# A change to a kernel

A Trainium2 kernel in raw Bass. Each change is traced through the code before it is run; then its result is given, and at the end why.

## The inputs

The reference program's inputs, by name, type and shape:

~~~text
x: float32 [128, 32, 128]
itok_B_0_15: int32 [128]
itok_B_0_8: int32 [128]
L0_cond_weights: float32 [16, 128, 128]
L0_cond_b: float32 [16, 128]
L0_ffn_w_router: float32 [16, 128]
L0_ffn_gate_up_proj: float32 [16, 128, 512]
L0_ffn_down_proj: float32 [16, 256, 128]
L0_ffn_w_gate: float32 [256, 128]
L0_ffn_w_up: float32 [256, 128]
L0_ffn_w_down: float32 [128, 256]
L1_cond_W1: float32 [10, 128, 32]
L1_cond_b1: float32 [10, 32]
L1_cond_W2: float32 [10, 32, 128]
L1_cond_b2: float32 [10, 128]
L1_cond_gamma: float32 [10, 128]
L1_cond_beta: float32 [10, 128]
L1_ffn_router_w: float32 [128, 8]
L1_ffn_w1: float32 [8, 128, 512]
L1_ffn_b1: float32 [8, 512]
L1_ffn_w2: float32 [8, 512, 128]
L1_ffn_b2: float32 [8, 128]
L1_ffn_sw1: float32 [128, 512]
L1_ffn_sb1: float32 [512]
L1_ffn_sw2: float32 [512, 128]
L1_ffn_sb2: float32 [128]
~~~

## The kernel

This version passes the check below. Parts that the changes do not touch are left out, as marked.

~~~python
import concourse.bass as bass
from concourse import mybir
from contextlib import ExitStack
def adaln_moe_two_layers(
    nc: bass.Bass,
    x: bass.AP,
    subj: bass.AP,
    lang: bass.AP,
    c0_w: bass.AP,
    c0_b: bass.AP,
    f0_router: bass.AP,
    f0_gate_up: bass.AP,
    f0_down: bass.AP,
    f0_sh_gate: bass.AP,
    f0_sh_up: bass.AP,
    f0_sh_down: bass.AP,
    c1_w1: bass.AP,
    c1_b1: bass.AP,
    c1_w2: bass.AP,
    c1_b2: bass.AP,
    c1_gamma: bass.AP,
    c1_beta: bass.AP,
# ... lines 23 to 32 left out
):
# ... lines 34 to 37 left out
    ALU = mybir.AluOpType
    ACT = mybir.ActivationFunctionType
    AX = mybir.AxisListType
    ds = bass.ds
    P = 128
    T, H = x.shape
    B = subj.shape[1]
    S = T // B
    NSUB = c0_w.shape[0]
    E0, _, F0x2 = f0_gate_up.shape
    F0 = F0x2 // 2
    C0 = F0 // P
    NLANG = c1_b2.shape[0]
    A = c1_w1.shape[1] // NLANG
    E1, _, F1 = f1_w1.shape
    C1 = F1 // P
    TOP_K = 2
    CAP = min(max(4, -(-TOP_K * 5 * T // (4 * E1))), T)
    SHARED_SCALE = 0.1
    LN_EPS = 1e-5
    BIG = 2.0 ** 120
    TINY = 1.1920929e-07
    FLOOR = -87.0
    NT = T // P
    G = 4
    NG = NT // G
    GB = G * P // S
    GP = G * P
    QB = P // S
    NLATE = 2
    NBLK = NT + E0 - 1
    NBLKP = -(-NBLK // 4) * 4
    U = 2
    UP = U * P
    GPE = CAP // UP
    NQ = E1 * GPE
    ROW = H + 2
    FAR = 65536
    DROP = 16384
    HID = NLANG * A
    NCH = -(-HID // P)
    TAIL = HID - (NCH - 1) * P
    LASTK = TAIL + NLANG
    KROWS = [P] * (NCH - 1) + [LASTK]
    assert CAP % UP == 0 and TAIL % 32 == 0 and NG % 2 == 0 and E1 % 2 == 0 and GPE % 2 == 1
    rows0 = nc.dram_tensor("rows0", (NBLKP * P, ROW), fp32).ap()
    back0 = nc.dram_tensor("back0", (T, H), fp32).ap()
    rows1 = nc.dram_tensor("rows1", (E1 * CAP, ROW), fp32).ap()
    back1 = nc.dram_tensor("back1", (TOP_K * T, H), fp32).ap()
    back1b = nc.dram_tensor("back1b", (T, H), fp32).ap()
# ... lines 88 to 95 left out
    with ctx:
        def sb(name, shape, dt=fp32):
            return ctx.enter_context(nc.sbuf_tensor(name, shape, dt))
        def sem(name):
            return ctx.enter_context(nc.semaphore(name))
# ... lines 101 to 103 left out
        with ExitStack() as layer0:
            def sb0(name, shape, dt=fp32):
                return layer0.enter_context(nc.sbuf_tensor(name, shape, dt))
            c0w = sb0("c0w", [P, NSUB * H])
            w_dn = sb0("w_dn", [P, E0 * C0 * H])
            w_guh = sb0("w_guh", [P, E0 * F0x2], fp32r)
            with nc.sbuf_tensor("w_raw", [P, E0 * F0x2], fp32) as w_raw:
                pass
            w_gul = sb0("w_gul", [P, E0 * F0x2], fp32r)
        assert 2 * (NCH * P + F1) <= NSUB * H
        a_w1h = sb("a_w1h", [P, NCH * P], fp32r)
        a_w1l = sb("a_w1l", [P, NCH * P], fp32r)
# ... lines 116 to 123 left out
        w2r = [sb(f"w2r{k}", [P, C1, H]) for k in range(2)]
        assert NG == 8 and F1 == G * H
        lastY = [b[:, :, :] for b in y0g + nrm] + [b[:, :].rearrange("p (i h) -> p i h", h=H) for b in w1r]
        NX = GPE
# ... lines 128 to 131 left out
        used = (2 * NG + 4 + 2) * GP + 10 * F1 + 2 * NX * ROW + 4 * H + 4 * GP + 2 * NCH * P
        sb("spare", [P, NSUB * H + E0 * (C0 * H + 2 * F0x2) - used])
        shg = sb("shg", [P, F0])
        shu = sb("shu", [P, F0])
        shd = sb("shd", [P, C0, H])
        rt0 = sb("rt0", [P, E0])
# ... lines 138 to 154 left out
        act0, act1 = (a[:, C0:C1, :].rearrange("p c t -> p (c t)") for a in act)
        assert 4 * H + 2 * F0 <= (C1 - C0) * GP
        blk_y = [act0[:, s * H:(s + 1) * H] for s in range(4)]
        blk_i = [sb(f"blk_i{s}", [P, 1], i32) for s in range(8)]
        blk_xh = [sb(f"blk_xh{k}", [P, P], fp32r) for k in range(2)]
        blk_xl = [sb(f"blk_xl{k}", [P, P], fp32r) for k in range(2)]
        blk_s = [act0[:, 4 * H + k * F0:4 * H + (k + 1) * F0] for k in range(2)]
        blk_a = [act1[:, k * F0:(k + 1) * F0] for k in range(2)]
        blk_aT = [act1[:, (2 + k) * F0:(3 + k) * F0] for k in range(2)]
        grp_i = [sb(f"grp_i{k}", [P, U], i32) for k in range(NX)]
        zrow = sb("zrow", [P, 1032])
# ... lines 166 to 182 left out
        RT = NT // 4
        assert RT % G == 0
        W = NT * E0
        assert W == NT * TOP_K * E1 and W == 512
        lg = sb("lg", [P, W])
        t1 = sb("t1", [P, W])
# ... lines 189 to 193 left out
        before = sb("before", [P, E1], bf16)
        keep = sb("keep", [P, W])
        NR = NT // RT
        KQ = E0 * RT
# ... lines 198 to 212 left out
        ones_f = sb("ones_f", [P, E0])
        assert E0 * RT == KQ and 2 * E0 * NR + 8 * E0 + 2 * KQ == W
        startE = t2[:, 0:NR * E0]
        stepE = t2[:, NR * E0:2 * NR * E0]
# ... lines 217 to 228 left out
        PS = [ctx.enter_context(nc.psum_tensor(f"PS{i}", [P, 512], fp32)) for i in range(8)]
# ... lines 230 to 234 left out
        g_ld = [sem(f"g_ld{r}") for r in range(E0 // 2)]
        g_hi = sem("g_hi")
        g_lo = sem("g_lo")
        e_xl = sem("e_xl")
        ld_dn = sem("ld_dn")
# ... lines 240 to 311 left out
        codes1 = sem("codes1")
        sc1 = [[sem(f"sc1_{k}{h}") for h in range(2)] for k in range(2)]
        s_sp = sem("s_sp")
        s_gu = sem("s_gu")
# ... lines 316 to 341 left out
        def at(ap, i):
            return ap[i] if isinstance(i, int) else ap[ds(i, 1)].squeeze(0)
        def residual(ops, eng, n):
            eng.wait_ge(y0_ld[n % 4], 16 * (n // 4 + 1))
            a = acc[:, n * G:(n + 1) * G, :]
            ops.tensor_tensor(a, a, y0g[n % 4][:, :, :], ALU.add).then_inc(x1_done, 1)
# ... lines 348 to 350 left out
        last_groups = [(i0 + n) // G - 1 for i0, n in zip(first_tiles, round_tiles)]
        assert RT == 2 * G and NG == 8
        def round_of(a, r):
            i0 = first_tiles[r]
            quarter = a[:, i0 // RT * RT * E1:(i0 // RT + 1) * RT * E1].rearrange("p (e i) -> p e i", i=RT)
            return quarter[:, :, i0 % RT:i0 % RT + round_tiles[r]]
        def split_rounds(n):
            return range(max(n - 3, 0) * (E0 // 2) // (NG - 2), max(n - 2, 0) * (E0 // 2) // (NG - 2))
        def tile(buf, i):
            return buf[:, i * P:(i + 1) * P]
        @block.sync
        def _(sp):
# ... lines 363 to 380 left out
            for r in range(E0 // 2):
                sp.dma_start(w_raw[:, r * 2 * F0x2:(r + 1) * 2 * F0x2].rearrange("p (e f) -> p e f", e=2),
                             f0_gate_up[2 * r:2 * r + 2].rearrange("e p f -> p e f")).then_inc(g_ld[r], 16)
            sp.dma_start(w_dn[:, :].rearrange("p (e c h) -> p e c h", e=E0, c=C0),
# ... lines 385 to 404 left out
            def load_block(j, s, first=False):
                if not first:
                    sp.wait_ge(e_ac, j - 3)
                sp.dma_start(blk_x[s][:, :], at(rows0_b, j)).then_inc(bx_ld[s], 16)
# ... lines 409 to 424 left out
            def load_weights(e, k, split=None):
                if split is not None:
                    sp.wait_ge(w_sp, split)
                sp.dma_start(w1r[k][:, :], at(f1_w1, e)).then_inc(w_ld[k], 16)
            def load_rest(e, k, free_at=None):
                if free_at is not None:
                    sp.wait_ge(q_oc, free_at)
                sp.dma_start(w2r[k][:, :, :], at(f1_w2, e).rearrange("(c p) h -> p c h", p=P)).then_inc(wb_ld[k], 16)
                sp.dma_start(b1r[k][:, :], at(f1_b1, e)).then_inc(wb_ld[k], 16)
                sp.dma_start(b2r[k][:, :], f1_b2[ds(e, 1), :].partition_broadcast(P)).then_inc(wb_ld[k], 16)
            def load_group(m, k, first=False):
                if not first:
                    sp.wait_ge(q_xt, m - (NX - 1))
                    sp.wait_ge(q_ix, m - (NX - 1))
                sp.dma_start(grp_x[k][:, :, :], at(rows1_q, m)).then_inc(gx_ld[k], 16)
# ... lines 440 to 442 left out
            for k in range(TOP_K):
                for h in range(2):
                    sp.wait_ge(sc1[k][h], 16 * (NT // 2))
            for m in range(NX):
                load_group(m, m, first=True)
# ... lines 448 to 475 left out
        @block.gpsimd
        def _(pool):
            gp = nc.gpsimd
            gp.memset(ident[:, :], 0.0).then_inc(poolk, 1)
            pool.wait_ge(poolk, 1)
            gp.affine_select(out=ident[:, :], in_=ident[:, :], compare_op=ALU.not_equal, fill=1.0,
                             base=0, pattern=[[-1, P]], channel_multiplier=1).then_inc(poolk, 1)
            gp.memset(zrow[:, :], 0.0).then_inc(poolk, 1)
            gp.memset(tri[:, :], -1.0).then_inc(poolk, 1)
            gp.memset(ones_b[:, :], 1.0).then_inc(poolk, 1)
            gp.memset(rst1[:, :], 1.0).then_inc(poolk, 1)
            gp.memset(rstL[:, :], 1.0).then_inc(poolk, 1)
            pool.wait_ge(poolk, 7)
            gp.affine_select(out=tri[:, :], in_=tri[:, :], compare_op=ALU.is_ge, fill=0.0,
                             base=0, pattern=[[-1, P]], channel_multiplier=1).then_inc(poolk, 1)
            gp.memset(rst1[:, :].rearrange("p (e i) -> p e i", i=RT)[:, :, 0:1], 0.0).then_inc(poolk, 1)
            gp.memset(rstL[:, :].rearrange("p (e i) -> p e i", i=NT)[:, :, 0:1], 0.0).then_inc(poolk, 1)
            gp.iota(rowI[:, :], pattern=[[1, 1]], base=0, channel_multiplier=1).then_inc(poolk, 1)
            gp.iota(codes[:, :], pattern=[[-P, NT]], base=FAR, channel_multiplier=-1,
                    allow_small_or_imprecise_dtypes=True).then_inc(poolk, 1)
            gp.iota(revE[:, :], pattern=[[-1, E0]], base=E0, channel_multiplier=0,
                    allow_small_or_imprecise_dtypes=True).then_inc(poolk, 1)
            gp.iota(baseE[:, :], pattern=[[CAP, E1]], base=-DROP, channel_multiplier=0,
                    allow_small_or_imprecise_dtypes=True).then_inc(poolk, 1)
            gp.iota(colL[:, 0:HID], pattern=[[1, NLANG], [0, A]], base=0, channel_multiplier=0,
                    allow_small_or_imprecise_dtypes=True).then_inc(poolk, 1)
            gp.iota(colL[:, HID:NCH * P], pattern=[[1, NCH * P - HID]], base=0, channel_multiplier=0,
                    allow_small_or_imprecise_dtypes=True).then_inc(poolk, 1)
            gp.memset(ones_f[:, :], 1.0).then_inc(poolk, 1)
            gp.memset(epsc[:, :], LN_EPS).then_inc(poolk, 1)
            pool.wait_ge(poolk, 18)
            gp.tensor_copy(disp[:, :, H:H + 1], codes[:, :].unsqueeze(2)).then_inc(codes0, 1)
            pool.wait_ge(zero0, 16 * (NBLKP // 4))
            pool.wait_ge(codes0, 1)
            for t in range(NT):
                if t % RT == 0:
                    pool.wait_ge(slots0, t // RT + 1)
                    pool.wait_ge(scored, t // RT + 1)
                    pool.wait_ge(tok_done, (t + RT) // G)
                gp.indirect_dma_start(rows0, bass.IndirectOffsetOnAxis(ap=slot[:, 0, t:t + 1], axis=0),
                                      disp[:, t, :], None, bounds_check=NBLKP * P - 1,
                                      oob_is_err=False).then_inc(sc0[t // G % 2], 16)
            last_token = pool.to_reg(T - 1)
            with pool.Fori(0, NBLKP // 8) as it:
                for c in range(8):
                    s = c % 4
                    pool.wait_ge(e_oc, it * 8 + (c + 1))
                    pool.sem_inc(pool_turn)
                    gp.indirect_dma_start(back0, bass.IndirectOffsetOnAxis(ap=blk_i[c][:, 0:1], axis=0),
                                          blk_y[s][:, :], None, bounds_check=last_token,
                                          oob_is_err=False).then_inc(by_st[s], 16)
            pool.wait_ge(acc0, NG - NLATE)
            pool.wait_ge(x1_done, 2)
            for n in range(2, NG):
                pool.wait_ge(acc0, n + 1)
                residual(gp, pool, n)
            pool.wait_ge(zero1, 16 * (E1 * CAP // (4 * P) + TOP_K * T // (8 * P)))
            HT = NT // 2
            for k in range(TOP_K):
                for t in range(NT):
                    if k == 0 and t in first_tiles:
                        r = first_tiles.index(t)
                        pool.wait_ge(slots1, r + 1)
                        pool.wait_ge(b_tk, (t + round_tiles[r]) // G)
                    if k == 1 and t == 0:
                        pool.wait_ge(slots1, NR1 + 1)
                    gp.indirect_dma_start(rows1, bass.IndirectOffsetOnAxis(ap=slot[:, k, t:t + 1], axis=0),
                                          disp[:, t, :], None, bounds_check=E1 * CAP - 1,
                                          oob_is_err=False).then_inc(sc1[k][t // HT], 16)
                    if (k, t) in ((0, NT - 8), (1, HT - 8)):
                        h = k
                        pool.wait_ge(sc1[0][h], 16 * HT)
                        half = slice(h * HT, (h + 1) * HT)
                        gp.tensor_scalar(disp[:, half, H:H + 1], codes[:, half].unsqueeze(2), float(-T), None,
                                         ALU.add).then_inc(codes1, 1)
                        pool.wait_ge(codes1, h + 1)
            last_row = pool.to_reg(TOP_K * T - 1)
            def scatter(q, v, back, last):
                k = v % 2
                pool.wait_ge(q_oc, q + 1)
                pool.sem_inc(pool_turn)
                for u in range(U):
                    gp.indirect_dma_start(back, bass.IndirectOffsetOnAxis(ap=grp_i[v % NX][:, u:u + 1], axis=0),
                                          grp_y[k][:, u, :], None, bounds_check=last,
                                          oob_is_err=False).then_inc(gy_st[k], 16)
            with pool.Fori(0, E1 // 2 - 1) as it:
                for v in range(2 * GPE):
                    scatter(it * (2 * GPE) + v, v, back1, last_row)
            pool.wait_ge(zeroB, 16 * (T // (8 * P)))
            for q in range(NQ - 2 * GPE, NQ):
                if q < NQ - GPE:
                    scatter(q, q, back1, last_row)
                else:
                    scatter(q, q, back1b, last_token)
        @block.scalar
        def _(eng):
            sc = nc.scalar
            def cp(dst, src):
                return sc.activation(dst, src, ACT.Copy)
            eng.dma_start(c0w[:, :].rearrange("p (s h) -> p s h", s=NSUB),
                          c0_w.rearrange("s p h -> p s h")).then_inc(ld_c0w, 16)
            eng.preload_act_table(ACT.Sigmoid)
            def copy_x(n):
                eng.wait_ge(pe_xt, n + 1)
                cp(xT[n % 2][:, :], PS[0][:, :]).then_inc(xT_done, 1)
            def sigmoid(r):
                eng.wait_ge(mx0, r + 1)
                sc.activation(disp[:, r * RT:(r + 1) * RT, H + 1], m1[:, r * RT:(r + 1) * RT],
                              ACT.Sigmoid).then_inc(scored, 1)
            copy_x(0)
            for n in range(NG + 1):
# ... lines 587 to 595 left out
                if n >= 1:
# ... lines 597 to 599 left out
                    for r in split_rounds(n):
                        eng.wait_ge(g_ld[r], 16)
                        for e in (2 * r, 2 * r + 1):
                            cp(w_guh[:, e * F0x2:(e + 1) * F0x2],
                               w_raw[:, e * F0x2:(e + 1) * F0x2]).then_inc(g_hi, 1)
            sigmoid(NR - 1)
            eng.preload_act_table(ACT.Silu)
            def shared0_silu(n):
                for c in range(C0):
                    eng.wait_ge(pe_gu, 2 * C0 * n + 2 * c + 1)
                    if n >= 1:
                        eng.wait_ge(act_done, C0 * (n - 1) + c + 1)
                    sc.activation(sil[:, c, :], PS[2 * c][:, :], ACT.Silu).then_inc(sil_done, 1)
            for n in range(NG - NLATE):
                shared0_silu(n)
            def copy_xT(j, k):
                eng.wait_ge(e_xt, j + 1)
                cp(blk_xh[k][:, :], PS[5 + k][:, 0:P]).then_inc(e_xc, 1)
            def silu(j, k, s):
                eng.wait_ge(e_gu, j + 1)
                sc.activation(blk_s[k][:, :], PS[k][:, 0:F0], ACT.Silu,
                              scale=blk_x[s][:, H + 1:H + 2]).then_inc(e_sl, 1)
            def copy_aT(j, k):
                eng.wait_ge(e_ta, j + 1)
                cp(blk_aT[k][:, :], PS[2 + k][:, 0:F0]).then_inc(e_at, 1)
            def act_stage(j, k, s, first=False, last=False):
                if not last:
                    copy_xT(j + 1, 1 - k)
                silu(j, k, s)
                if not first:
                    copy_aT(j - 1, 1 - k)
# ... lines 631 to 642 left out
            def copy_x1(n):
                eng.wait_ge(b_xt, n + 1)
                cp(xh[n % 2][:, :], PS[0][:, :]).then_inc(b_xc, 1)
            def copy_rows(m):
                eng.wait_ge(b_bt, m + 1)
                cp(disp[:, m * G:(m + 1) * G, 0:H],
                   PS[6][:, :].rearrange("p (i h) -> p i h", h=H)).then_inc(b_tk, 1)
            def shared1_silu(n):
                for c in range(C1):
                    eng.wait_ge(s_gu, C1 * n + c + 1)
                    eng.wait_ge(b_w2, NG)
                    if n >= 2:
                        eng.wait_ge(s_dn, n - 1)
                    sc.activation(act[n % 2][:, c, :], PS[c][:, :], ACT.Silu,
                                  bias=sb1[:, c:c + 1]).then_inc(s_sl, 1)
# ... lines 658 to 691 left out
            def q_copy(q, k):
                eng.wait_ge(q_xt, q + 1)
                cp(xh[k][:, 0:UP], PS[0][:, 0:UP]).then_inc(q_xc, 1)
            def q_silu(q, k, e, biases=None):
                if biases is not None:
                    eng.wait_ge(wb_ld[e], biases)
                for c in range(C1):
                    if c % 2 == 0:
                        eng.wait_ge(q_gu, q * (C1 // 2) + (c // 2 + 1))
                    sc.activation(act[k][:, c, 0:UP], PS[1 + k * (C1 // 2) + c // 2][:, (c % 2) * UP:(c % 2 + 1) * UP],
                                  ACT.Silu, bias=b1r[e][:, c:c + 1]).then_inc(q_sl, 1)
            def q_stage(q, b, it48=0, last=False):
                if not last:
                    q_copy(q + 1, (b + 1) % 2)
                q_silu(q, b % 2, b // GPE % 2,
                       it48 + (b // (2 * GPE) + 1) * 48 if b % GPE == 0 else None)
# ... lines 708 to 712 left out
            def scale_second(g):
                eng.wait_ge(fy_ld[g], 16 * TOP_K)
                for i in range(G):
                    ins = sc.activation(back[1][g][:, i, :], back[1][g][:, i, :], ACT.Copy,
                                        scale=wk[:, 1, g * G + i:g * G + i + 1])
                ins.then_inc(f_sc, 1)
# ... lines 719 to 731 left out
        def _(dve):
            v = nc.vector
            chain = [0]
            def link(ins):
                chain[0] += 1
                ins.then_inc(dch, 1)
                dve.wait_ge(dch, chain[0])
            def bc(ap, shape):
                return ap.to_broadcast(shape)
# ... lines 741 to 759 left out
            def first_max(vals, ne, keys, out, i0, n):
                shape = [P, n, ne]
                w3 = lambda a: a[:, i0 * ne:(i0 + n) * ne].rearrange("p (i e) -> p i e", e=ne)
                top, best = m1[:, i0:i0 + n], m3[:, i0:i0 + n]
                link(v.tensor_reduce(top, w3(vals), AX.X, ALU.max))
                link(v.tensor_tensor(w3(keys), w3(vals), bc(top.unsqueeze(2), shape), ALU.is_equal))
                link(v.tensor_tensor(w3(keys), w3(keys), bc(revE[:, E0 - ne:E0].unsqueeze(1), shape), ALU.mult))
                link(v.tensor_reduce(best, w3(keys), AX.X, ALU.max))
                link(v.tensor_tensor(out, w3(keys), bc(best.unsqueeze(2), shape), ALU.is_equal))
# ... lines 769 to 771 left out
            def own(a, r):
                return et(a[:, r * KQ:(r + 1) * KQ], RT)
            def first_expert(r):
                first_max(lg, E0, t1, own(mask, r).rearrange("p e i -> p i e"), r * RT, RT)
                v.engine_nop().then_inc(mx0, 1)
                both = slice(r * KQ, (r + 1) * KQ)
                link(v.tensor_tensor_scan(seen[:, both], rst1[:, :], mask[:, both], 0.0, ALU.mult, ALU.add))
                v.engine_nop().then_inc(mk0, 1)
            over = [P, E0, RT]
            def read_rank(r):
                dve.wait_ge(pe_rank0, r + 1)
                total, later = (page[0], page[7])[r % 2], (page[7], page[0])[r % 2]
                link(v.tensor_tensor(later, total, PS[6][:, 3 * P:3 * P + E0], ALU.add))
                link(v.tensor_tensor(et(rank, RT), et(PS[6][:, 2 * P:3 * P], RT), bc(total.unsqueeze(2), over), ALU.add))
                v.engine_nop().then_inc(rk0, 1)
            def page_slots(r):
# ... lines 788 to 794 left out
                link(v.tensor_copy(holds, padI[:, :]))
                link(v.tensor_tensor(fresh, holds, held, ALU.subtract))
                if r == 0:
                    link(v.tensor_tensor_scan(end[:, :], ones_f[:, :], fresh, 0.0, ALU.mult, ALU.add))
                else:
                    link(v.tensor_tensor_scan(gap, ones_f[:, :], fresh, 0.0, ALU.mult, ALU.add))
                    link(v.tensor_scalar(end[:, :], gap, before_end[:, E0 - 1:E0], None, ALU.add))
                link(v.tensor_tensor(at_new, end[:, :], holds, ALU.subtract))
                if r > 0:
                    link(v.tensor_tensor(gap, at_old, at_new, ALU.subtract))
                    link(v.tensor_tensor(et(older, RT), et(rank, RT), bc(held.unsqueeze(2), over), ALU.is_lt))
                    link(v.tensor_tensor(et(older, RT), et(older, RT), bc(gap.unsqueeze(2), over), ALU.mult))
# ... lines 807 to 810 left out
                v.tensor_copy(slot[:, 0, r * RT:(r + 1) * RT], slotF[:, 0, r * RT:(r + 1) * RT]).then_inc(slots0, 1)
                link(v.tensor_tensor(startE[:, r * E0:(r + 1) * E0], end[:, :], fresh, ALU.subtract))
                if r == 0:
                    link(v.tensor_copy(at_old, at_new))
                elif r < NR - 1:
                    link(v.scalar_tensor_tensor(out=gap, in0=fresh, scalar=0.0, in1=gap, op0=ALU.is_gt, op1=ALU.mult))
                    link(v.tensor_tensor(at_old, at_old, gap, ALU.subtract))
            for n in range(NG + 1):
                if n >= 1:
# ... lines 820 to 827 left out
                if n >= 3 and n % 2 == 1:
                    page_slots((n - 3) // 2)
                if n == 0:
                    dve.wait_ge(pe_tab, 1)
                    link(v.tensor_copy(c0bT[:, :], PS[6][:, 0:B]))
                    link(v.tensor_copy(gamT[:, :], PS[6][:, B:2 * B]))
                    link(v.tensor_copy(betT[:, :], PS[6][:, 2 * B:3 * B]))
                    v.engine_nop().then_inc(tab_done, 1)
                if n >= 1:
                    dve.wait_ge(pe_l, n)
                    v.tensor_copy(lg[:, m * G * E0:n * G * E0], PS[6][:, 0:G * E0]).then_inc(lg_done, 1)
                    if n * G % RT == 0:
                        dve.wait_ge(lg_done, n)
                        first_expert(n * G // RT - 1)
            def glu0(n):
                for c in range(C0):
                    dve.wait_ge(sil_done, C0 * n + c + 1)
                    dve.wait_ge(pe_gu, 2 * C0 * n + 2 * c + 2)
                    if n >= 2:
                        dve.wait_ge(pe_dn, n - 1)
                    v.tensor_tensor(act[n % 2][:, c, :], PS[2 * c + 1][:, :], sil[:, c, :],
                                    ALU.mult).then_inc(act_done, 1)
            def add0(n):
                dve.wait_ge(pe_dn, n + 1)
                a = acc[:, n * G:(n + 1) * G, :]
                v.tensor_tensor(a, a, PS[4][:, :].rearrange("p (i h) -> p i h", h=H), ALU.add).then_inc(acc0, 1)
            glu0(0)
            read_rank(NR - 1)
            page_slots(NR - 1)
            link(v.scalar_tensor_tensor(out=rank[:, 0:NR * E0], in0=startE, scalar=blkF[:, 0:1], in1=stepE,
                                        op0=ALU.is_le, op1=ALU.mult))
            v.tensor_reduce(bexpF[:, :], rank[:, 0:NR * E0], AX.X, ALU.add).then_inc(bx_rows, 1)
            def low_half(e):
                cols = slice(e * F0x2, (e + 1) * F0x2)
                dve.wait_ge(g_hi, e + 1)
                v.tensor_tensor(w_gul[:, cols], w_raw[:, cols], w_guh[:, cols].bitcast(fp32),
                                ALU.subtract).then_inc(g_lo, 1)
            for n in range(1, NG - NLATE + 1):
                if n < NG - NLATE:
                    glu0(n)
                add0(n - 1)
                for e in range(4 * n - 4, min(4 * n, E0)):
                    low_half(e)
                if n == 2:
                    dve.wait_ge(pe_bx, 1)
                    v.tensor_scalar(w_at[:, 0:NBLKP, 0], PS[6][0:1, 0:NBLKP], float(F0x2), None, ALU.mult)
                    v.tensor_scalar(w_at[:, 2:NBLKP + 2, 1], PS[6][0:1, 0:NBLKP], float(C0 * H), None,
                                    ALU.mult).then_inc(blocks0, 1)
            def index(c, turn):
                dve.wait_ge(bx_ld[c % 4], turn * 32 + (c // 4 + 1) * 16)
                v.tensor_scalar(blk_i[c][:, :], blk_x[c % 4][:, H:H + 1], -1.0, float(FAR), ALU.mult,
                                ALU.add).then_inc(e_ix, 1)
            def low(j, k):
                dve.wait_ge(e_xc, j + 1)
                v.tensor_tensor(blk_xl[k][:, :], PS[5 + k][:, 0:P], blk_xh[k][:, :].bitcast(fp32),
                                ALU.subtract).then_inc(e_xl, 1)
            def glu(j, k, s):
                dve.wait_ge(e_sl, j + 1)
                v.scalar_tensor_tensor(out=blk_a[k][:, :], in0=PS[k][:, F0:F0x2], scalar=blk_x[s][:, H + 1:H + 2],
                                       in1=blk_s[k][:, :], op0=ALU.mult, op1=ALU.mult).then_inc(e_ac, 1)
            def result(j, s, stored=None):
                dve.wait_ge(e_dn, j + 1)
                if stored is not None:
                    dve.wait_ge(by_st[s], stored)
                v.tensor_copy(blk_y[s][:, :], PS[4 if s % 2 == 0 else 7][:, 0:H]).then_inc(e_oc, 1)
            def dve_stage(j, c, turn=0, stored=None):
                if not (isinstance(j, int) and j + 1 == NBLKP):
                    low(j + 1, (c + 1) % 2)
                index(c, turn)
                glu(j, c % 2, c % 4)
                if not (isinstance(j, int) and j < 2):
                    result(j - 2, (c - 2) % 4, stored)
            low(0, 0)
            for j in range(8):
                dve_stage(j, j, stored=16 if j >= 6 else None)
# ... lines 903 to 905 left out
            for j in range(NBLKP - 8, NBLKP):
# ... lines 907 to 910 left out
                if j == NBLKP - 6:
                    v.tensor_tensor(a_w1l[:, :], a_w1[:, :], a_w1h[:, :].bitcast(fp32), ALU.subtract).then_inc(b_ws, 1)
                if j == NBLKP - 5:
                    link(v.tensor_copy(sw1h[:, :], sw1[:, :]))
                if j == NBLKP - 4:
                    v.tensor_tensor(sw1l[:, :], sw1[:, :], sw1h[:, :].bitcast(fp32), ALU.subtract).then_inc(b_ws, 1)
            for j in range(NBLKP - 2, NBLKP):
                result(j, j % 4, 16 * (j // 4))
            WE = NT * E1
            L3 = [P, NT, E1]
            def first_choices(r):
                i0 = first_tiles[r]
                cols = slice(i0 // RT * RT * E1, (i0 // RT + 1) * RT * E1)
                first_max(lg, E1, t2, round_of(mask, r).rearrange("p e i -> p i e"), i0, round_tiles[r])
                link(v.tensor_tensor_scan(seen[:, cols], rst1[:, 0:E1 * RT], mask[:, cols], 0.0, ALU.mult, ALU.add))
                v.engine_nop().then_inc(mk1, 1)
            def first_slots(r):
# ... lines 928 to 943 left out
            def x1_low(n):
                dve.wait_ge(b_xc, n + 1)
                if n >= 2:
                    dve.wait_ge(b_w1, NCH * (n - 1))
                v.tensor_tensor(xl[n % 2][:, :], PS[0][:, :], xh[n % 2][:, :].bitcast(fp32),
                                ALU.subtract).then_inc(b_xl, 1)
            def split_features(n):
                dve.wait_ge(b_w1, NCH * min(NG - 1 + n, NG))
                if n >= 2:
                    dve.wait_ge(s_gu, C1 * (n - 1))
                f = featT[:, n * GP:(n + 1) * GP]
                link(v.tensor_copy(xh[n % 2][:, :], f))
                v.tensor_tensor(xl[n % 2][:, :], f, xh[n % 2][:, :].bitcast(fp32), ALU.subtract).then_inc(s_sp, 1)
            assert NLATE == 2
            glu0(NG - 2)
            residual(v, dve, 0)
# ... lines 960 to 1009 left out
            def add1(n):
                dve.wait_ge(s_dn, n + 1)
                a = acc[:, n * G:(n + 1) * G, :]
                link(v.scalar_tensor_tensor(out=a, in0=PS[4][:, :].rearrange("p (i h) -> p i h", h=H),
                                            scalar=SHARED_SCALE, in1=a, op0=ALU.mult, op1=ALU.add))
                v.tensor_tensor(a, a, bc(sb2[:, :].unsqueeze(1), [P, G, H]), ALU.add).then_inc(s_ac, 1)
# ... lines 1016 to 1018 left out
            rie = lambda a: a.rearrange("p (r i e) -> p r i e", e=E1, i=RT)
            link(v.tensor_tensor(te(t1[:, 0:WE], E1), te(lg[:, 0:WE], E1), bc(m1[:, :].unsqueeze(2), L3), ALU.subtract))
            link(v.tensor_scalar(rie(t2[:, 0:WE]), parts(mask[:, 0:WE]), FLOOR, None, ALU.mult))
            link(v.scalar_tensor_tensor(out=t2[:, 0:WE], in0=t1[:, 0:WE], scalar=FLOOR, in1=t2[:, 0:WE],
                                        op0=ALU.max, op1=ALU.min))
            first_max(t2, E1, t1, by_t(mask[:, WE:2 * WE], NT), 0, NT)
            link(v.tensor_tensor_scan(seen[:, WE:2 * WE], rstL[:, :], mask[:, WE:2 * WE], 0.0, ALU.mult, ALU.add))
            v.engine_nop().then_inc(mk1, 1)
            link(v.tensor_scalar(sb2[:, :], sb2[:, :], SHARED_SCALE, None, ALU.mult))
            dve.wait_ge(pe_rank1, NR1 + 1)
            link(v.tensor_scalar(cnt1[:, :], PS[6][:, 0:E1], float(CAP), None, ALU.min))
            link(v.tensor_tensor(et(t1[:, 0:WE], NT), et(PS[5][:, 0:WE], NT), bc(cnt1[:, :].unsqueeze(2), [P, E1, NT]),
                                 ALU.add))
            two = slice(WE, 2 * WE)
            link(v.scalar_tensor_tensor(out=keep[:, two], in0=t1[:, 0:WE], scalar=float(CAP), in1=mask[:, two],
                                        op0=ALU.is_lt, op1=ALU.mult))
# ... lines 1035 to 1041 left out
            v.tensor_tensor(te(t1[:, 0:WE], E1), te(lg[:, 0:WE], E1), bc(m1[:, :].unsqueeze(2), L3),
                            ALU.subtract).then_inc(ex_in, 1)
            for n in range(2):
                add1(n)
# ... lines 1046 to 1066 left out
            def q_index(k, turn):
                dve.wait_ge(gx_ld[k], turn * 16 + 16)
                v.tensor_scalar(grp_i[k][:, :], grp_x[k][:, :, H], -1.0, float(FAR), ALU.mult,
                                ALU.add).then_inc(q_ix, 1)
            def q_token(q, k, turn):
                dve.wait_ge(q_ix, q)
                dve.wait_ge(gx_ld[k], turn * 16 + 16)
                link(v.tensor_scalar(tokF[:, :], grp_x[k][:, :, H], -1.0, float(FAR), ALU.mult, ALU.add))
                link(v.tensor_scalar(tokK[:, :], tokF[:, :], float(T), float(-T), ALU.is_ge, ALU.mult))
                v.tensor_tensor(grp_i[k][:, :], tokF[:, :], tokK[:, :], ALU.add).then_inc(q_ix, 1)
            def q_low(q, k):
                dve.wait_ge(q_xc, q + 1)
                v.tensor_tensor(xl[k][:, 0:UP], PS[0][:, 0:UP], xh[k][:, 0:UP].bitcast(fp32),
                                ALU.subtract).then_inc(q_xl, 1)
            def split_weights(k, loaded, e2):
                dve.wait_ge(w_ld[k], loaded)
                v.tensor_copy(w1h[k][:, :], w1r[k][:, :]).then_inc(w_sp, 1)
                dve.wait_ge(w_sp, e2 + 1)
                v.tensor_tensor(w1l[k][:, :], w1r[k][:, :], w1h[k][:, :].bitcast(fp32), ALU.subtract).then_inc(w_sp, 1)
            def q_result(q, k, e, turn=None):
                dve.wait_ge(q_dn, q + 1)
                if turn is not None:
                    dve.wait_ge(gy_st[k], turn * (16 * U))
                v.tensor_tensor(grp_y[k][:, :, :], PS[5 + k][:, 0:UP].rearrange("p (u h) -> p u h", h=H),
                                bc(b2r[e][:, :].unsqueeze(1), [P, U, H]), ALU.add).then_inc(q_oc, 1)
            def q_stage(q, b, it2=0, itg=0, it4=0, it16=0):
                if not (isinstance(q, int) and q + 2 >= NQ):
                    if isinstance(q, int) and q + 2 >= NQ - GPE:
                        q_token(q + 2, (b + 2) % NX, it2 + (b + 2) // NX)
                    else:
                        q_index((b + 2) % NX, it2 + (b + 2) // NX)
                    q_low(q + 2, b % 2)
                q_result(q, b % 2, b // GPE % 2, itg + b // 2 if b >= 2 else None)
                if b % (2 * GPE) == 1:
                    split_weights(1, it16 + 16 * (b // (2 * GPE) + 1), it4 + (b // (2 * GPE) * 4 + 2))
                if b % (2 * GPE) == GPE + 1 and not (isinstance(q, int) and q + GPE >= NQ):
                    split_weights(0, it16 + 16 * (b // (2 * GPE) + 2), it4 + (b // (2 * GPE) * 4 + 4))
# ... lines 1104 to 1114 left out
            def add_first(g):
                dve.wait_ge(fy_ld[g], 16 * TOP_K)
                for i in range(G):
                    t = g * G + i
                    ins = v.scalar_tensor_tensor(out=acc[:, t, :], in0=back[0][g][:, i, :], scalar=wk[:, 0, t:t + 1],
                                                 in1=acc[:, t, :], op0=ALU.mult, op1=ALU.add)
                ins.then_inc(f_k0, 1)
            def group(g):
                return acc[:, g * G:(g + 1) * G, :]
# ... lines 1124 to 1149 left out
        def _(pe):
            def tr(dst, src, k=P):
                return nc.tensor.transpose(dst, src, ident[0:k, 0:k])
            def x_in(n):
                pe.wait_ge(x_ld[n], 16)
                if n >= 1:
                    pe.wait_ge(xT_done, n)
                for i in range(G):
                    last = tr(tile(PS[0], i), acc[:, n * G + i, :])
                last.then_inc(pe_xt, 1)
            def keep_busy(bank, n):
                for _ in range(n):
                    mm(bank[:, :], ident[:, :], zrow[:, 0:512], start=True, stop=True)
            def rank0(r):
                both = slice(r * KQ, (r + 1) * KQ)
                if r == 0:
                    pe.wait_ge(poolk, 18)
                pe.wait_ge(mk0, r + 1)
                pe.wait_ge(lg_done, min(2 * r + 2, NG))
                mm(PS[6][:, 2 * P:3 * P], tri[:, :], mask[:, both], start=True, stop=False)
                mm(PS[6][:, 2 * P:3 * P], ones_b[:, :], seen[:, both], start=False, stop=True)
                mm(PS[6][:, 3 * P:3 * P + E0], ones_b[:, :],
                   seen[:, both].rearrange("p (e i) -> p e i", i=RT)[:, :, RT - 1],
                   start=True, stop=True).then_inc(pe_rank0, 1)
# ... lines 1174 to 1177 left out
            for n in range(NG + 1):
# ... lines 1179 to 1212 left out
                if n >= 1:
# ... lines 1214 to 1218 left out
                    if n >= 3:
                        pe.wait_ge(rk0, min((n - 1) // 2, NR - 1))
                    for i in range(G):
                        last = mm(PS[6][:, i * E0:(i + 1) * E0], tile(featT, m * G + i), rt0[:, :],
# ... lines 1223 to 1227 left out
            def shared0_up(n):
                for c in range(C0):
                    for w, b in ((shg, 2 * c), (shu, 2 * c + 1)):
                        if n >= 1:
                            pe.wait_ge(act_done, C0 * (n - 1) + c + 1)
                        mm(PS[b][:, :], w[:, c * P:(c + 1) * P], featT[:, n * GP:(n + 1) * GP],
                           start=True, stop=True).then_inc(pe_gu, 1)
            def shared0_down(n):
                pe.wait_ge(act_done, C0 * (n + 1))
                if n >= 1:
                    pe.wait_ge(acc0, n)
                for i in range(G):
                    for c in range(C0):
                        last = mm(tile(PS[4], i), tile(act[n % 2][:, c, :], i), shd[:, c, :],
                                  start=c == 0, stop=c == C0 - 1)
                last.then_inc(pe_dn, 1)
# ... lines 1244 to 1254 left out
            def x_tr(j, s, turn, k):
                pe.wait_ge(bx_ld[s], turn * 16 + 16)
                tr(PS[5 + k][:, 0:P], blk_x[s][:, 0:H]).then_inc(e_xt, 1)
            def gate_up(j, k, off):
                pe.wait_ge(e_xl, j + 1)
                high, low = (w[:, ds(off, F0x2)] for w in (w_guh, w_gul))
                mm(PS[k][:, :], blk_xh[k][:, :], high, start=True, stop=False)
                mm(PS[k][:, :], blk_xh[k][:, :], low, start=False, stop=False)
                mm(PS[k][:, :], blk_xl[k][:, :], high, start=False, stop=True).then_inc(e_gu, 1)
            def a_tr(j, k):
                pe.wait_ge(e_ac, j + 1)
                for c in range(C0):
                    last = tr(tile(PS[2 + k], c), tile(blk_a[k], c))
                last.then_inc(e_ta, 1)
            def down(j, k, off, first=False):
                pe.wait_ge(e_at, j + 1)
                if not first:
                    pe.wait_ge(e_oc, j - 1)
                for c in range(C0):
                    last = mm(PS[4 if k == 0 else 7][:, 0:H], blk_aT[k][:, c * P:(c + 1) * P],
                              w_dn[:, ds(off + c * H, H)], start=c == 0, stop=c == C0 - 1)
                last.then_inc(e_dn, 1)
            def offsets(j, n):
                _, vals = nc.values_load_multi_w_load_instructions(
                    w_at[0:1, ds(j, n), :].rearrange("o j k -> o (j k)"), engines=(mybir.EngineType.PE,), min_val=0,
                    max_val=(E0 - 1) * max(F0x2, C0 * H),
                    skip_runtime_bounds_check_because="a count of at most E0 - 1, times the stride")
                return vals[0::2], [nc.s_assert_within(
                    v, 0, (E0 - 1) * C0 * H, skip_runtime_bounds_check_because="the down weights' stride")
                    for v in vals[1::2]]
            pe.wait_ge(acc0, NG - NLATE)
            pe.wait_ge(blocks0, 1)
            pe.wait_ge(slots0, NR)
            pe.wait_ge(tok_done, NG)
            pe.wait_ge(g_lo, E0)
            pe.wait_ge(ld_dn, 16)
            def pe_stages(j0, turn, offs_g, offs_d):
                for i in range(len(offs_g)):
                    j = j0 + i
                    static = isinstance(j, int)
                    if not (static and j == NBLKP - 1):
                        x_tr(j + 1, (i + 1) % 4, turn + (i + 1) // 4, (i + 1) % 2)
                    gate_up(j, i % 2, offs_g[i])
                    if not (static and j < 2):
                        down(j - 2, i % 2, offs_d[i], first=static and j < 4)
                    if not (static and j < 1):
                        a_tr(j - 1, (i + 1) % 2)
            x_tr(0, 0, 0, 0)
            pe_stages(0, 0, *offsets(0, 4))
            with pe.Fori(0, (NBLKP - 8) // 8) as it:
                pe_stages(it * 8 + 4, it * 2 + 1, *offsets(it * 8 + 4, 8))
            og, od = offsets(NBLKP - 4, 6)
            pe_stages(NBLKP - 4, NBLKP // 4 - 1, og[:4], od[:4])
            down(NBLKP - 2, 0, od[4])
            a_tr(NBLKP - 1, 1)
            down(NBLKP - 1, 1, od[5])
            pe.wait_ge(ld_l1, 16 * (2 * (NCH - 1) + 8))
            def x1_in(n):
                pe.wait_ge(x1_done, n + 1)
                if n >= 1:
                    pe.wait_ge(b_xl, n)
                for i in range(G):
                    last = tr(tile(PS[0], i), acc[:, n * G + i, :])
                last.then_inc(b_xt, 1)
            WE = NT * E1
            def rank1(r):
                i0, n = first_tiles[r], round_tiles[r]
# ... lines 1322 to 1333 left out
            def shared1_up(n, k, chunks=range(C1)):
                pe.wait_ge(s_sp, n + 1)
                for c in chunks:
                    if not (isinstance(n, int) and n == 0):
                        pe.wait_ge(s_sl, n * C1 - C1 + (c + 1))
                    high, low = sw1h[:, c * P:(c + 1) * P], sw1l[:, c * P:(c + 1) * P]
                    mm(PS[c][:, :], high, xh[k][:, :], start=True, stop=False)
                    mm(PS[c][:, :], high, xl[k][:, :], start=False, stop=False)
                    mm(PS[c][:, :], low, xh[k][:, :], start=False, stop=True).then_inc(s_gu, 1)
# ... lines 1343 to 1350 left out
            for n in range(NG + 3):
# ... lines 1352 to 1360 left out
                if n < NG:
# ... lines 1362 to 1364 left out
                    for c in range(NCH):
                        cols = slice(c * P, (c + 1) * P)
                        mm(PS[1 + c][:, :], a_w1h[:, cols], xh[n % 2][:, :], start=True, stop=False)
                        mm(PS[1 + c][:, :], a_w1l[:, cols], xh[n % 2][:, :], start=False, stop=False)
                    pe.wait_ge(b_xl, n + 1)
                    for c in range(NCH):
                        cols = slice(c * P, (c + 1) * P)
                        mm(PS[1 + c][:, :], a_w1h[:, cols], xl[n % 2][:, :], start=False, stop=False)
                        mm(PS[1 + c][:, :].rearrange("p (b s) -> p b s", s=S), other[:, cols],
                           hot1b[:, n * GB:(n + 1) * GB].unsqueeze(2).to_broadcast([NLANG, GB, S]),
                           start=False, stop=True).then_inc(b_w1, 1)
# ... lines 1376 to 1416 left out
            def shared1_down(n, k):
                pe.wait_ge(s_sl, n * C1 + C1)
                if not (isinstance(n, int) and n == 0):
                    pe.wait_ge(s_ac, n)
                for i in range(G):
                    for c in range(C1):
                        last = mm(tile(PS[4], i), tile(act[k][:, c, :], i), sw2[:, c, :],
                                  start=c == 0, stop=c == C1 - 1)
                last.then_inc(s_dn, 1)
# ... lines 1426 to 1439 left out
            def q_tr(k, turn):
                pe.wait_ge(gx_ld[k], turn * 16 + 16)
                for u in range(U):
                    last = tr(tile(PS[0], u), grp_x[k][:, u, 0:H])
                last.then_inc(q_xt, 1)
            def q_up(q, k, e):
                for c in range(C1):
                    y = PS[1 + k * (C1 // 2) + c // 2][:, (c % 2) * UP:(c % 2 + 1) * UP]
                    high, low = (w[e][:, c * P:(c + 1) * P] for w in (w1h, w1l))
                    mm(y, high, xh[k][:, 0:UP], start=True, stop=False)
                    mm(y, high, xl[k][:, 0:UP], start=False, stop=False)
                    last = mm(y, low, xh[k][:, 0:UP], start=False, stop=True)
                    if c % 2 == 1:
                        last.then_inc(q_gu, 1)
            def q_down(q, k, e, first=False):
                pe.wait_ge(q_sl, q * C1 + C1)
                if not first:
                    pe.wait_ge(q_oc, q - 1)
                for u in range(U):
                    for c in range(C1):
                        last = mm(PS[5 + k][:, u * P:(u + 1) * P], act[k][:, c, u * P:(u + 1) * P],
                                  w2r[e][:, c, :], start=c == 0, stop=c == C1 - 1)
                last.then_inc(q_dn, 1)
            def q_stage(q, w, e, we, k, turn, weights=None, first=False, last=False):
                pe.wait_ge(q_xl, q + 1)
                if not last:
                    q_tr(k, turn)
                if weights is not None:
                    pe.wait_ge(w_sp, weights)
                q_up(q, w, e)
                if not (isinstance(q, int) and q == 0):
                    q_down(q - 1, 1 - w, we, first=first)
            def q_args(b, it2=0, it4=0):
                return (b % 2, b // GPE % 2, (b - 1) // GPE % 2, (b + 1) % NX, it2 + (b + 1) // NX,
                        it4 + 2 * (b // GPE + 1) if b % GPE == 0 else None)
# ... lines 1475 to 1487 left out
def kernel(**inputs):
# ... lines 1489 to 1528 left out
    args = [nc.dram_tensor(f"in_{k}", a.shape, mybir.dt.from_np(a.dtype), kind="ExternalInput").ap()
            for k, a in arrays.items()]
    res = nc.dram_tensor("out_x", (nb * ns, h), mybir.dt.float32, kind="ExternalOutput").ap()
# ... lines 1532 to 1535 left out
~~~

## The check

Each version is built for the chip and then run in the instruction-level simulator with its race detector on. The run must end, and the outputs must be finite and agree with the reference within bounds. A version can fail by a data race, a semaphore race, a deadlock, NaN or inf, wrong values, a read of memory that it has not written, or a refusal by the build. The simulator fills memory that was never written with NaN and refuses most reads of bytes that still belong to an earlier tile. The race detector takes semaphore waits and drains, with what follows from them, as order. Queue order serves between TensorE's matmuls and transposes, except in the row-tile case below; on another engine it does not order a compute instruction's write after an earlier compute instruction's read, whatever the distance. It also counts as data races, when nothing orders them, two engines on one PSUM bank and 32-partition quadrant, reads included; two matmuls from different row tiles of one tiling mode into one bank and quadrant; and two Pool instructions in which different Q7 cores both read or both write the same 16 partitions, the cores being counted from each operand's start partition. A wait on an engine's compute instruction covers its earlier compute instructions. Most reads of SBUF or PSUM bytes last written under another tensor's name are refused, padding included.

## Change 1, to the kernel above

~~~diff
--- before.py
+++ after.py
@@ -505,6 +505,12 @@
             gp.memset(epsc[:, :], LN_EPS).then_inc(poolk, 1)
             pool.wait_ge(poolk, 18)
             gp.tensor_copy(disp[:, :, H:H + 1], codes[:, :].unsqueeze(2)).then_inc(codes0, 1)
+            def low_half(h):
+                cols = slice(h * F0, (h + 1) * F0)
+                pool.wait_ge(g_hi, h // 2 + 1)
+                gp.tensor_tensor(w_gul[:, cols], w_raw[:, cols], w_guh[:, cols].bitcast(fp32),
+                                 ALU.subtract).then_inc(g_lo, 1)
+            assert E0 * 2 == NT
             pool.wait_ge(zero0, 16 * (NBLKP // 4))
             pool.wait_ge(codes0, 1)
             for t in range(NT):
@@ -515,6 +521,7 @@
                 gp.indirect_dma_start(rows0, bass.IndirectOffsetOnAxis(ap=slot[:, 0, t:t + 1], axis=0),
                                       disp[:, t, :], None, bounds_check=NBLKP * P - 1,
                                       oob_is_err=False).then_inc(sc0[t // G % 2], 16)
+                low_half(t)
             last_token = pool.to_reg(T - 1)
             with pool.Fori(0, NBLKP // 8) as it:
                 for c in range(8):
@@ -539,6 +546,9 @@
                         pool.wait_ge(b_tk, (t + round_tiles[r]) // G)
                     if k == 1 and t == 0:
                         pool.wait_ge(slots1, NR1 + 1)
+                    if k * NT + t >= 2:
+                        kl, tl = divmod(k * NT + t - 2, NT)
+                        pool.wait_ge(sc1[kl][tl // HT], 16 * (tl % HT + 1))
                     gp.indirect_dma_start(rows1, bass.IndirectOffsetOnAxis(ap=slot[:, k, t:t + 1], axis=0),
                                           disp[:, t, :], None, bounds_check=E1 * CAP - 1,
                                           oob_is_err=False).then_inc(sc1[k][t // HT], 16)
@@ -857,17 +867,10 @@
             link(v.scalar_tensor_tensor(out=rank[:, 0:NR * E0], in0=startE, scalar=blkF[:, 0:1], in1=stepE,
                                         op0=ALU.is_le, op1=ALU.mult))
             v.tensor_reduce(bexpF[:, :], rank[:, 0:NR * E0], AX.X, ALU.add).then_inc(bx_rows, 1)
-            def low_half(e):
-                cols = slice(e * F0x2, (e + 1) * F0x2)
-                dve.wait_ge(g_hi, e + 1)
-                v.tensor_tensor(w_gul[:, cols], w_raw[:, cols], w_guh[:, cols].bitcast(fp32),
-                                ALU.subtract).then_inc(g_lo, 1)
             for n in range(1, NG - NLATE + 1):
                 if n < NG - NLATE:
                     glu0(n)
                 add0(n - 1)
-                for e in range(4 * n - 4, min(4 * n, E0)):
-                    low_half(e)
                 if n == 2:
                     dve.wait_ge(pe_bx, 1)
                     v.tensor_scalar(w_at[:, 0:NBLKP, 0], PS[6][0:1, 0:NBLKP], float(F0x2), None, ALU.mult)
@@ -1286,7 +1289,7 @@
             pe.wait_ge(blocks0, 1)
             pe.wait_ge(slots0, NR)
             pe.wait_ge(tok_done, NG)
-            pe.wait_ge(g_lo, E0)
+            pe.wait_ge(g_lo, 2 * E0)
             pe.wait_ge(ld_dn, 16)
             def pe_stages(j0, turn, offs_g, offs_d):
                 for i in range(len(offs_g)):
~~~

### Trace

1. The hunks in order.
   - Pool: defines `low_half(h)`, which works on `F0` columns of `w_gul`, `w_raw`, `w_guh`, waits on `g_hi` and increments `g_lo`. It also asserts `E0 * 2 == NT`.
   - Pool: calls `low_half(t)` after each scatter into `rows0`.
   - Pool: before layer 1 scatter number `k * NT + t`, adds a wait on `sc1[kl][tl // HT]` for the scatter two places earlier.
   - Vector: removes `low_half(e)`, its `g_hi` waits and its calls.
   - TensorE: `g_lo` is now awaited at `2 * E0` instead of `E0`.

2. Sizes. `NG == 8` and `G = 4` give NT = 32, T = 4096, RT = 8, NR = 4. `W = NT * E0 == 512` gives E0 = 16. The assert 16 * 2 == 32 holds. HT = 16. Half h covers columns h*F0 to (h+1)*F0, so h = 0..31 covers 32*F0 = E0*F0x2 columns, each once. `g_lo` ends at 32, which equals the new `2 * E0`.

3. Does each half read finished high parts? ACT increments `g_hi` once per expert, in rising order of e. h = 0 and 1 wait for 1, h = 15 waits for 8, and h = 31 waits for 16. Expert h // 2 is copied after `g_hi` reaches h // 2 + 1. That ACT copy itself follows `eng.wait_ge(g_ld[r], 16)`, so the load is ordered before Pool's read of `w_raw` too.

4. Shared bytes. `w_raw` is opened and closed before `w_gul` is allocated, so the two occupy the same range. Each instruction reads `w_raw[:, cols]` and writes `w_gul[:, cols]` at the same place, element by element, with 4-byte elements. The ACT copy, the other reader of those bytes, is behind `g_hi`. No later reader uses the `w_raw` name for a finished half, because halves do not overlap and h = 1 reads only the second half of expert 0. The names therefore stay consistent.

5. Operand legality. All three operands are in SBUF, start at partition 0 and have 128 partitions. GpSimd may read and write SBUF, and `residual(gp, pool, n)` already runs a `tensor_tensor` there. The output is `fp32r`. The Trainium skill does not say whether a Pool `tensor_tensor` rounds to that type, so a small doubt remains about a build rule or precision. Two Pool instructions touching the same partitions start at partition 0 on every operand, so the same core serves the same 16 partitions.

6. Can the Pool waits close a cycle? `split_rounds(n)` with E0 // 2 = 8 and NG - 2 = 6 gives n=3: {0}, n=4: {1}, n=5: {2,3}, n=6: {4}, n=7: {5}, n=8: {6,7}. All 16 copies are therefore issued inside ACT's `range(NG + 1)` loop.
   - Trip t = 0: Pool waits for slots0 1, scored 1 and tok_done 2, scatters, then waits for g_hi 1, from ACT at n = 3.
   - Trip t = 15: it waits for g_hi 8, from the copies at n = 5.
   - Trip t = 24: it waits for slots0 4, from `page_slots(NR - 1)`. The printed part of that path on Vector needs `pe_rank0`, `sil_done` and `pe_gu`, none of which comes from these Pool trips.
   - Trip t = 31: it waits for g_hi 16, from n = 8.
   
   TensorE waits for `g_lo` only before the block phase. The printed ACT and Vector lines up to there need nothing from the scatters. No cycle appears. Part of `page_slots` is left out.

7. What did the removed Vector waits order? `dve.wait_ge(g_hi, e + 1)` gave Vector knowledge of ACT's copies. Vector still waits on `sil_done` in `glu0(n)`, and ACT issues the Silu instructions after all copies and after `sigmoid(NR - 1)`. A wait on an engine's compute instruction covers its earlier compute instructions, so Vector's later rewrites of `m1` and other ACT inputs remain ordered. Later writers over the `w_gul` range follow TensorE's reads in the block phase, and TensorE starts those after `pe.wait_ge(g_lo, 2 * E0)`. Pool's writes precede them by that chain.

8. `g_lo` now has only Pool as its incrementing engine. The single printed wait is for the full 32, so no mix of increments can mislead it.

9. The new layer 1 wait at its first trips. For k = 0, t = 0 and t = 1 nothing is awaited, and both scatters increment `sc1[0][0]` by 16. At t = 2, `divmod(0, 32)` gives kl = 0, tl = 0, so Pool waits for `sc1[0][0]` >= 16. At that point scatters 0 and 1 have both been issued on that one semaphore, and nothing has waited between them. Which scatter supplies the 16? The Trainium skill's page on DMA says a DMA raises its semaphore by +1 from each of up to 16 engines that finish independently, and that with two DMAs in flight on one semaphore the earlier one's count can be filled by the later one's early completions. So 16 can be reached by, say, 12 from scatter 0 and 4 from scatter 1. The value does not identify scatter 0.

10. Does the Pool queue settle that? The same page says that nothing orders DMAs across the 16 engines and that sharing a queue is not a substitute for a completion wait. The question from step 9 therefore stays open in the code: different increments can meet this wait.

11. Middle trip: k = 0, t = 10 gives tl = 8, a wait for `sc1[0][0]` >= 144. Ten scatters (0 to 9) have been issued on it, 160 in all, so scatter 9 can fill scatter 8's share. At k = 0, t = 17, tl = 15, the wait is for 256 on `sc1[0][0]`, which is the full total, and scatter 16 uses `sc1[0][1]`, so this one is sound. At k = 0, t = 18, tl = 16, the wait is for `sc1[0][1]` >= 16 with scatters 16 and 17 both on it, and the fault returns. Last trip: k = 1, t = 31, tl = 29, HT index 1, waits for 16 * 14 = 224 with 15 scatters (240) issued on `sc1[1][1]`, again ambiguous.

12. How do the kernel's other DMA waits look? `pool.wait_ge(sc1[0][h], 16 * HT)` and SP's waits on `sc1[k][h]` ask for the full 256. `gy_st[k]` is awaited at 32 per turn, and the next pair is issued only after `q_oc`, which follows that wait. `g_ld[r]` is one semaphore per load. Those are unambiguous by construction; the added waits are the ones that take an intermediate count with a second DMA in flight.

13. Is there a hang in the new waits? Each target counts only scatters already issued, for example 16 at t = 2 with 32 coming. They end. No data dependence rests on them either: `codes1` is still guarded by the full counts, so values would be right.

14. Weighing. The moved subtraction holds on ordering, aliasing, coverage and the `g_lo` total, leaving only the doubt over the `fp32r` output on Pool. The added throttle is a wait that increments from two outstanding scatters can jointly meet, from k = 0, t = 2 onwards on every schedule, since the program structure alone decides it. The expected first failure is a report of a semaphore race on `sc1`. It would pass only if the detector treats same-queue Pool DMAs as finishing in order.

Verdict before the run: it fails with a semaphore race (chance of passing: 17 in 100).

### Result

The version failed with a semaphore race.

~~~text
SemaphoreRace: Pool (I-731) waits for semaphore $207 sc1_00 >= 16, which can be met by Pool (I-725) (incremented it to 16) and also by Pool (I-728) (incremented it to 32): on hardware the wait may pass after either.
~~~

## Trying a fix

Step 9 names this fault: `$207 sc1_00 >= 16` is the wait at t = 2, I-725 and I-728 being scatters 0 and 1. A repair must await every scatter issued. Waiting before each even t keeps two in flight and cures step 11's other trips.

~~~diff
--- before.py
+++ after.py
@@ -547,6 +547,6 @@
                     if k == 1 and t == 0:
                         pool.wait_ge(slots1, NR1 + 1)
-                    if k * NT + t >= 2:
-                        kl, tl = divmod(k * NT + t - 2, NT)
+                    if t % 2 == 0 and k * NT + t >= 2:
+                        kl, tl = divmod(k * NT + t - 1, NT)
                         pool.wait_ge(sc1[kl][tl // HT], 16 * (tl % HT + 1))
                     gp.indirect_dma_start(rows1, bass.IndirectOffsetOnAxis(ap=slot[:, k, t:t + 1], axis=0),
~~~

At t = 2 the target is 32 with two scatters issued, at t = 16 it is 256 on `sc1[0][0]`, and at k = 1, t = 30 it is 224 with fourteen issued. Every target is the whole issued sum, and later increments come after the wait. HT = 16 is even, so no pair straddles two semaphores. No semaphore or buffer is added. The remaining risk is a fault in the moved subtraction, or in left-out lines, that the first report hid. Chance of passing: 86 in 100.

The patched version passed the check.

The run confirms the whole-sum targets and, with them, the moved subtraction; it was not made on a chip. The patch cures the fault. It gives up one overlap: an even scatter now also waits for its predecessor, so pairs no longer slide. "A repair must await every scatter issued" is too strong: only those issued on the awaited semaphore count, and separate semaphores for the two in flight would serve as well.

## Why change 1 failed

The deciding rule is in the message, that a wait must not be one that either of two increments can meet, and in the Trainium skill's page on DMA: early engine completions of a later DMA can fill an earlier one's count. Before the change, the printed waits on `sc1` asked only for 256, the full total of a semaphore.

On a chip the wait could pass early, but no data rests on it: `disp` was rewritten only behind the full 256, and SP also waits for 256. Only the throttle would loosen; not run on a chip.

The trace in hindsight. The forecast was right, by the true cause. Steps 9 and 11 decided it, and their numbers recount correctly.

Step 3 has one false sentence, "Expert h // 2 is copied after `g_hi` reaches h // 2 + 1": ACT's copy itself raises `g_hi` to that value, and Pool's subtraction is what waits for it.

The patched version keeps the Pool `low_half` and passes, so step 5's doubt over an `fp32r` output on Pool is settled for build and simulator. Step 6's cycle check, which partly rested on left-out `page_slots` lines, is borne out, as is step 7's ordering.

To carry over. When a wait for an older DMA is added as a throttle, count the DMAs already issued on its semaphore. If the target is below that total, a later DMA can fill the count, unless it was issued only after a wait that saw the counted DMAs complete. Either await the whole total issued, or give DMAs in flight together separate semaphores and recount the other waits on them.
